# A change to a kernel

A Trainium2 kernel in Tile for eight cores. Each change is traced through the code before it is run; then its result is given, and at the end why.

## The inputs

From the reference program:

~~~python
kernel_name = 'mk_adaln_ffn_d1_seqx_r4_78fc6b'
~~~

The reference program's inputs, by name, type and shape, before any split over the cores:

~~~text
x: bfloat16 [32, 256, 256]
cond_512: bfloat16 [32, 128]
L0_cond_k_aff_w: bfloat16 [256, 128]
L0_cond_k_aff_b: bfloat16 [256]
L0_cond_k_w: bfloat16 [256, 256]
L0_cond_k_b: bfloat16 [256]
L0_cond_o_aff_w: bfloat16 [256, 128]
L0_cond_o_aff_b: bfloat16 [256]
L0_cond_o_w: bfloat16 [256, 256]
L0_cond_o_b: bfloat16 [256]
L0_ffn_router_w: bfloat16 [16, 256]
L0_ffn_gate_up_proj: bfloat16 [16, 256, 512]
L0_ffn_down_proj: bfloat16 [16, 256, 256]
L0_ffn_shared_gate_w: bfloat16 [1024, 256]
L0_ffn_shared_up_w: bfloat16 [1024, 256]
L0_ffn_shared_down_w: bfloat16 [256, 1024]
~~~

## The kernel

This version passes the check below.

~~~python
import concourse.bass as bass
from concourse import mybir
BF = mybir.dt.bfloat16
F32 = mybir.dt.float32
I32 = mybir.dt.int32
U32 = mybir.dt.uint32
ACT = mybir.ActivationFunctionType
OP = mybir.AluOpType
AX = mybir.AxisListType
PE = mybir.EngineType.PE
NB = 23
NPAIR = 12
SLOTS = NPAIR * 128
def input_shard_spec():
    cores = ("core_a", "core_b", "hbm")
    return {"x": (cores, None, None), "cond_512": (cores, None)}
def kernel(tc, ins, outs):
    nc = tc.nc
    with (
        tc.sbuf_pool(name="const", bufs=1) as cp,
        tc.sbuf_pool(name="work", bufs=1) as wp,
        tc.tile_pool(name="dram", bufs=1, space=bass.MemoryType.DRAM) as dp,
        tc.tile_pool(name="ps", bufs=8, space=bass.MemoryType.PSUM) as pp,
    ):
        _body(tc, nc, ins, outs, cp, wp, dp, pp)
def _body(tc, nc, ins, outs, cp, wp, dp, pp):
        x = ins["x"]
        out = outs[0]
        def bank(shape=(128, 512), dt=F32):
            return pp.tile(list(shape), dt, name="bank", tag="bank")
        def after(inst, prev, sync=True):
            tc.add_manual_dep(
                inst.ins,
                prev.ins.name,
                mybir.DependencyInfo(
                    mybir.DependencyClass.Sync if sync else mybir.DependencyClass.NoSync,
                    mybir.DependencyReason.DATA,
                ),
            )
        setup_pool = tc.sbuf_pool(name="setup", bufs=1)
        sp_ = setup_pool.__enter__()
        ip = sp_.tile([128, 1], I32, name="ip")
        nc.gpsimd.iota(ip[:], pattern=[[0, 1]], base=0, channel_multiplier=1)
        iff = cp.tile([128, 128], I32, name="iff")
        nc.gpsimd.iota(iff[:], pattern=[[1, 128]], base=0, channel_multiplier=0)
        pq = sp_.tile([128, 2], I32, name="pq")
        nc.vector.tensor_scalar(pq[:, 0:1], ip[:], 4, None, op0=OP.arith_shift_right)
        nc.vector.tensor_scalar(pq[:, 1:2], ip[:], 15, None, op0=OP.bitwise_and)
        fq = sp_.tile([128, 128], I32, name="fq")
        nc.vector.tensor_scalar(fq[:], iff[:], 4, None, op0=OP.arith_shift_right)
        pf = sp_.tile([128, 3], F32, name="pf")
        nc.vector.tensor_copy(pf[:, 0:1], ip[:])
        nc.vector.tensor_copy(pf[:, 1:3], pq[:])
        ff = cp.tile([128, 128], F32, name="ff")
        nc.vector.tensor_copy(ff[:], iff[:])
        fqf = sp_.tile([128, 128], F32, name="fqf")
        nc.vector.tensor_copy(fqf[:], fq[:])
        ident = cp.tile([128, 128], BF, name="ident")
        nc.vector.tensor_scalar(ident[:], ff[:], pf[:, 0:1], None, op0=OP.is_equal)
        ut = cp.tile([128, 128], BF, name="ut")
        nc.vector.tensor_scalar(ut[:], ff[:], pf[:, 0:1], None, op0=OP.is_gt)
        bdneg = cp.tile([128, 128], BF, name="bdneg")
        nc.vector.tensor_scalar(bdneg[:], fqf[:], pf[:, 1:2], -1.0, op0=OP.is_equal, op1=OP.mult)
        cmask = cp.tile([128, 8], F32, name="cmask")
        nc.vector.tensor_scalar(cmask[:], ff[:, 0:8], pf[:, 1:2], None, op0=OP.is_equal)
        cbias = cp.tile([128, 8], F32, name="cbias")
        nc.vector.tensor_scalar(cbias[:], cmask[:], 30000.0, -30000.0, op0=OP.mult, op1=OP.add)
        hmask = cp.tile([128, 16], BF, name="hmask")
        last_mask = nc.vector.tensor_scalar(hmask[:], ff[:, 0:16], pf[:, 2:3], None, op0=OP.is_equal)
        ones = cp.tile([128, 128], BF, name="ones")
        nc.vector.memset(ones[:], 1.0)
        Kb = wp.tile([128, 8, 16, 64], BF, name="Kb", tag="Kb")
        warm = sp_.tile([128, 1], F32, name="warm")
        eps = cp.tile([128, 1], F32, name="eps")
        nc.vector.memset(eps[:], 1e-8)
        nc.scalar.activation(warm[:], eps[:], ACT.Sqrt)
        cond = sp_.tile([4, 128], BF, name="cond")
        aff = sp_.tile([128, 2, 2, 128], BF, name="aff")
        w_k = sp_.tile([128, 2, 256], BF, name="w_k")
        w_kp = sp_.tile([128, 2, 256], BF, name="w_kp")
        w_o = sp_.tile([128, 2, 256], BF, name="w_o")
        rt = sp_.tile([16, 256], BF, name="rt")
        x_sb = cp.tile([128, 8, 256], BF, name="x_sb")
        affb = sp_.tile([128, 2, 2], BF, name="affb")
        bias = cp.tile([128, 2, 2], BF, name="bias")
        bkp = sp_.tile([128, 2], BF, name="bkp")
        nc.sync.dma_start(out=aff[:, 0], in_=ins["L0_cond_k_aff_w"][:, :].rearrange("(h p) s -> p h s", p=128))
        nc.scalar.dma_start(out=cond[:], in_=ins["cond_512"][:, :])
        nc.scalar.dma_start(out=aff[:, 1], in_=ins["L0_cond_o_aff_w"][:, :].rearrange("(h p) s -> p h s", p=128))
        nc.sync.dma_start(out=x_sb[:, 0:4], in_=x[0:2, :, :].rearrange("b (h p) i -> p (b h) i", p=128))
        nc.scalar.dma_start(out=affb[:, 0, :], in_=ins["L0_cond_k_aff_b"][:].rearrange("(h p) -> p h", p=128))
        for oh in range(2):
            nc.sync.dma_start(
                out=w_kp[:, oh, :],
                in_=ins["L0_cond_k_w"][oh * 128 : (oh + 1) * 128, :].rearrange("(h d) s -> d h s", d=16),
            )
        nc.scalar.dma_start(out=affb[:, 1, :], in_=ins["L0_cond_o_aff_b"][:].rearrange("(h p) -> p h", p=128))
        nc.scalar.dma_start(out=w_k[:], in_=ins["L0_cond_k_w"][:, :].rearrange("(h p) s -> p h s", p=128))
        nc.sync.dma_start(out=w_o[:], in_=ins["L0_cond_o_w"][:, :].rearrange("(h p) s -> p h s", p=128))
        nc.sync.dma_start(out=x_sb[:, 4:8], in_=x[2:4, :, :].rearrange("b (h p) i -> p (b h) i", p=128))
        nc.sync.dma_start(out=rt[:], in_=ins["L0_ffn_router_w"][:, :])
        sg = sp_.tile([128, 8, 256], BF, name="sg")
        su = sp_.tile([128, 8, 256], BF, name="su")
        sd = sp_.tile([128, 2, 1024], BF, name="sd")
        nc.sync.dma_start(out=sg[:], in_=ins["L0_ffn_shared_gate_w"][:, :].rearrange("(c p) h -> p c h", p=128))
        nc.sync.dma_start(out=su[:], in_=ins["L0_ffn_shared_up_w"][:, :].rearrange("(c p) h -> p c h", p=128))
        for n, nm in enumerate(("L0_cond_k_b", "L0_cond_o_b")):
            nc.gpsimd.dma_start(out=bias[:, n, :], in_=ins[nm][:].rearrange("(h p) -> p h", p=128))
        for oh in range(2):
            nc.gpsimd.dma_start(
                out=bkp[:, oh : oh + 1],
                in_=ins["L0_cond_k_b"][oh * 128 : (oh + 1) * 128].rearrange("(h d one) -> d h one", d=16, one=1),
            )
        nc.gpsimd.memset(Kb[:], 0.0)
        wgu = cp.tile([128, 16, 2, 512], BF, name="wgu")
        wdn = cp.tile([128, 16, 2, 256], BF, name="wdn")
        xd = dp.tile([SLOTS, 256], BF, name="xd")
        yds = [dp.tile([SLOTS, 256], BF, name=f"yd{c}") for c in range(2)]
        zero = cp.tile([128, 256], BF, name="zero")
        nc.vector.memset(zero[:], 0.0)
        def transpose_to(dst, srcs):
            b = bank((128, 1024), BF)
            n = 0
            for s in srcs:
                k = s.shape[0]
                nc.tensor.transpose(b[: s.shape[1], n : n + k], s, ident[:k, :k])
                n += k
            return b, n
        def evac(i, o, s):
            if i % 2:
                nc.scalar.copy(o, s)
            else:
                nc.vector.tensor_copy(o, s)
        affT = sp_.tile([128, 512], BF, name="affT")
        condT = sp_.tile([128, 4], BF, name="condT")
        affbf = sp_.tile([128, 2, 2], F32, name="affbf")
        b, n = transpose_to(None, [cond[:], aff[:, 0, 0], aff[:, 0, 1], aff[:, 1, 0], aff[:, 1, 1]])
        nc.vector.tensor_copy(condT[:], b[:, 0:4])
        nc.vector.tensor_copy(affT[:], b[:, 4:516])
        after(nc.vector.tensor_copy(affbf[:], affb[:]), last_mask, False)
        sty_ps = bank()
        for m in range(2):
            for ih in range(2):
                c = (m * 2 + ih) * 4
                nc.tensor.matmul(
                    sty_ps[:, c : c + 4],
                    lhsT=affT[:, (m * 2 + ih) * 128 : (m * 2 + ih + 1) * 128],
                    rhs=condT[:],
                    start=(c == 0),
                    stop=(c == 12),
                    skip_group_check=True,
                )
        sty = cp.tile([128, 2, 2, 4], F32, name="sty")
        nc.vector.tensor_tensor(
            sty[:].rearrange("p a b c -> p (a b) c"),
            sty_ps[:, 0:16].rearrange("p (a c) -> p a c", c=4),
            affbf[:].rearrange("p a b -> p (a b)").unsqueeze(2).to_broadcast([128, 4, 4]),
            op=OP.add,
        )
        sty2 = sp_.tile([128, 2, 2, 4], F32, name="sty2")
        s2 = sp_.tile([128, 2, 2, 2, 4], BF, name="s2")
        nc.vector.tensor_tensor(sty2[:], sty[:], sty[:], op=OP.mult)
        nc.vector.tensor_copy(s2[:, :, :, 0], sty2[:])
        nc.vector.tensor_tensor(s2[:, :, :, 1], sty2[:], s2[:, :, :, 0], op=OP.subtract)
        rT = sp_.tile([128, 2, 16], BF, name="rT")
        dem = cp.tile([128, 3, 2, 4], F32, name="dem")
        def setup_k(prev):
            b, n = transpose_to(None, [w_k[:, oh, ih * 128 : (ih + 1) * 128] for ih in range(2) for oh in range(2)])
            t_ = cp.tile([128, 2, 256], BF, name="wkT")
            after(nc.vector.tensor_copy(t_[:].rearrange("p a b -> p (a b)"), b[:, 0:512]), prev, False)
            pi = fq
            pp2 = sp_.tile([128, 512], F32, name="pp2", tag="wf2")
            pif, pm = pp2[:, 0:128], pp2[:, 128:256]
            nc.vector.tensor_scalar(pi[:], iff[:], 15, 3, op0=OP.bitwise_and, op1=OP.arith_shift_left)
            nc.vector.tensor_copy(pif, pi[:])
            nc.vector.tensor_tensor(pif, pif, fqf[:], op=OP.add)
            nc.vector.tensor_scalar(pm, pif, pf[:, 0:1], None, op0=OP.is_equal)
            d_ps = bank()
            nc.tensor.matmul(
                d_ps[:, 0:8], lhsT=pm, rhs=dem[:, 1].rearrange("p a b -> p (a b)"), start=True, stop=True
            )
            nc.vector.tensor_copy(dem[:, 0].rearrange("p a b -> p (a b)"), d_ps[:, 0:8])
            return t_
        def setup_weight(nm, m, wsrc, pool, fast):
            srcs = [wsrc[:, oh, ih * 128 : (ih + 1) * 128] for ih in range(2) for oh in range(2)]
            if nm == "o":
                srcs += [rt[:, 0:128], rt[:, 128:256]]
            b, n = transpose_to(None, srcs)
            t_ = pool.tile([128, 2, 256], BF, name=f"w{nm}T")
            h2 = sp_.tile([128, 2, 2, 256], BF, name=f"w{nm}2", tag="w2", bufs=2)
            f2 = sp_.tile([128, 512], F32, name=f"w{nm}f", tag="wf2")
            flat = t_[:].rearrange("p a b -> p (a b)")
            nc.vector.tensor_copy(flat, b[:, 0:512])
            if nm == "o":
                nc.vector.tensor_copy(rT[:].rearrange("p a b -> p (a b)"), b[:, 512:544])
            hi = h2[:, 0].rearrange("p a b -> p (a b)")
            lo = h2[:, 1].rearrange("p a b -> p (a b)")
            if fast:
                nc.scalar.activation(hi, flat, ACT.Square)
                nc.vector.tensor_tensor(f2[:], flat, flat, op=OP.mult)
                nc.vector.tensor_tensor(lo, f2[:], hi, op=OP.subtract)
            else:
                nc.scalar.activation(hi, flat, ACT.Square)
                nc.gpsimd.tensor_tensor(f2[:], flat, flat, op=OP.mult)
                nc.gpsimd.tensor_tensor(lo, f2[:], hi, op=OP.subtract)
            var_ps = bank()
            n = 0
            for oh in range(2):
                for ih in range(2):
                    for wl, sl in ((0, 0), (0, 1), (1, 0)):
                        nc.tensor.matmul(
                            var_ps[:, oh * 4 : oh * 4 + 4],
                            lhsT=h2[:, wl, ih, oh * 128 : (oh + 1) * 128],
                            rhs=s2[:, 0 if m < 2 else 1, ih, sl],
                            start=(n == 0),
                            stop=(n == 11),
                            skip_group_check=True,
                        )
                        n += 1
            sq = sp_.tile([128, 8], F32, name="sq", bufs=3)
            nc.scalar.activation(sq[:], var_ps[:, 0:8], ACT.Sqrt, bias=eps[:, 0:1])
            nc.vector.reciprocal(dem[:, m].rearrange("p a b -> p (a b)"), sq[:])
            if nm == "o":
                nc.scalar.activation(warm[:], sq[:, 0:1], ACT.Exp, scale=0.0)
            return t_
        vf = cp.tile([128, 2, 2], F32, name="vf")
        bkpf = cp.tile([128, 2], F32, name="bkpf")
        after(nc.vector.tensor_copy(bkpf[:], bkp[:]), last_mask, False)
        after(nc.vector.tensor_copy(vf[:], bias[:]), last_mask, False)
        sgT = cp.tile([128, 2, 8, 128], BF, name="sgT")
        suT = cp.tile([128, 2, 8, 128], BF, name="suT")
        sdT = cp.tile([128, 8, 256], BF, name="sdT")
        def shared_weights():
            i = 0
            for src, dst in ((sg, sgT), (su, suT)):
                for ih in range(2):
                    b, n = transpose_to(None, [src[:, c, ih * 128 : (ih + 1) * 128] for c in range(8)])
                    evac(i, dst[:, ih].rearrange("p a b -> p (a b)"), b[:])
                    i += 1
            for half in range(2):
                b, n = transpose_to(
                    None, [sd[:, hc, c * 128 : (c + 1) * 128] for c in range(half * 4, half * 4 + 4) for hc in range(2)]
                )
                evac(i, sdT[:, half * 4 : half * 4 + 4].rearrange("p a b -> p (a b)"), b[:])
                i += 1
        Kd = [dp.tile([2, 8, 16, 8, 64], BF, name=f"Kd{c}") for c in range(2)]
        Vd = [dp.tile([8, 2, 128, 128], BF, name=f"Vd{c}") for c in range(2)]
        Ad = [dp.tile([8, 256, 128], BF, name=f"Ad{c}") for c in range(2)]
        hT = cp.tile([128, 2, 1024], BF, name="hT")
        rev = cp.tile([128, 16], F32, name="rev")
        nc.vector.tensor_scalar(rev[:], ff[:, 0:16], -1.0, 16.0, op0=OP.mult, op1=OP.add)
        thr = cp.tile([128, 7], F32, name="thr")
        nc.vector.tensor_scalar(thr[:], ff[:, 0:7], 64.0, 64.0, op0=OP.mult, op1=OP.add)
        e64 = cp.tile([128, 16], F32, name="e64")
        nc.vector.tensor_scalar(e64[:], ff[:, 0:16], 64.0, None, op0=OP.mult)
        c960 = cp.tile([128, 16], F32, name="c960")
        nc.vector.tensor_scalar(c960[:], ff[:, 0:16], -64.0, 960.0, op0=OP.mult, op1=OP.add)
        def project_x(c):
            xh = wp.tile([128, 2, 512], BF, name="xh")
            xl = wp.tile([128, 2, 512], BF, name="xl")
            tbs = []
            for ih in range(2):
                tb = bank((128, 1024), BF)
                for t in range(4):
                    nc.tensor.transpose(
                        tb[:, t * 128 : (t + 1) * 128], x_sb[:, c * 4 + t, ih * 128 : (ih + 1) * 128], ident[:]
                    )
                tbs.append(tb)
            for ih in range(2):
                for b2 in range(2):
                    sl = slice(b2 * 256, (b2 + 1) * 256)
                    s = sty[:, 0, ih, c * 2 + b2 : c * 2 + b2 + 1]
                    nc.scalar.activation(xh[:, ih, sl], tbs[ih][:, sl], ACT.Copy, scale=s)
            return xh, xl, tbs
        def project_k(c, xh):
            Ks = wp.tile([128, 2, 8, 64], BF, name="Ks")
            for oh in range(2):
                kp = bank()
                for ih in range(2):
                    nc.tensor.matmul(kp[:], lhsT=wkTp[:, ih, oh * 128 : (oh + 1) * 128], rhs=xh[:, ih], start=(ih == 0), stop=(ih == 1))
                for b2 in range(2):
                    bb = c * 2 + b2
                    src = kp[:, b2 * 256 : (b2 + 1) * 256].rearrange("p (t g) -> p t g", t=4)
                    dst = Ks[:, oh, b2 * 4 : b2 * 4 + 4]
                    sc, bi = dem[:, 1, oh, bb : bb + 1], bkpf[:, oh : oh + 1]
                    if b2:
                        last = nc.vector.tensor_scalar(dst, src, sc, bi, op0=OP.mult, op1=OP.add)
                    else:
                        nc.scalar.activation(dst, src, ACT.Identity, scale=sc, bias=bi)
                nc.sync.dma_start(
                    out=Kd[c][oh].rearrange("t d h g -> (d h) t g"), in_=Ks[:, oh]
                )
            return last
        def load_kp(c):
            Kp = wp.tile([128, 2, 8, 64], BF, name="Kp", bufs=2)
            nc.sync.dma_start(
                out=Kp[:].rearrange("p o h g -> p o (h g)"), in_=Kd[c][:].rearrange("o t d h g -> (t d) o (h g)")
            )
            return Kp
        def project_v(c, xh, xl, tbs):
            for ih in range(2):
                for b2 in range(2):
                    sl = slice(b2 * 256, (b2 + 1) * 256)
                    s = sty[:, 0, ih, c * 2 + b2 : c * 2 + b2 + 1]
                    nc.vector.scalar_tensor_tensor(
                        xl[:, ih, sl], tbs[ih][:, sl], s, xh[:, ih, sl], op0=OP.mult, op1=OP.subtract
                    )
            Vs = wp.tile([128, 2, 8, 2, 64], BF, name="Vs", bufs=2)
            for oh in range(2):
                vp = bank()
                k = 0
                for ih in range(2):
                    for xx in (xh, xl):
                        vm = nc.tensor.matmul(
                            vp[:], lhsT=wkT[:, ih, oh * 128 : (oh + 1) * 128], rhs=xx[:, ih], start=(k == 0), stop=(k == 3)
                        )
                        if c:
                            after(vm, chain["mm"], False)
                        k += 1
                src = [vp[:, b2 * 256 : (b2 + 1) * 256].rearrange("p (t g) -> p t g", t=4) for b2 in range(2)]
                hi = [Vs[:, oh, b2 * 4 : b2 * 4 + 4, 0] for b2 in range(2)]
                vfl = wp.tile([128, 2, 4, 64], F32, name="vfl")
                for b2 in range(2):
                    bb = c * 2 + b2
                    d = nc.vector.tensor_scalar(
                        vfl[:, b2], src[b2], dem[:, 0, oh, bb : bb + 1], vf[:, 0, oh : oh + 1], op0=OP.mult, op1=OP.add
                    )
                    if c:
                        after(d, chain["qb"], False)
                for b2 in range(2):
                    bb = c * 2 + b2
                    nc.scalar.activation(
                        hi[b2], src[b2], ACT.Identity, scale=dem[:, 0, oh, bb : bb + 1], bias=vf[:, 0, oh : oh + 1]
                    )
                    nc.gpsimd.tensor_tensor(Vs[:, oh, b2 * 4 : b2 * 4 + 4, 1], vfl[:, b2], hi[b2], op=OP.subtract)
                nc.gpsimd.dma_start(
                    out=Vd[c][:, oh].rearrange("t p g -> p t g"), in_=Vs[:, oh].rearrange("p t l g -> p t (l g)")
                )
        def load_vt(c):
            Vt = wp.tile([128, 17, 2, 64], BF, name="Vt", tag="Vt", bufs=2)
            nc.vector.memset(Vt[:, 16], 1.0)
            nc.gpsimd.dma_start(
                out=Vt[:, 0:16].rearrange("p d l g -> p (d l g)"),
                in_=Vd[c][:].rearrange("t o (h d) g -> (t o h) (d g)", h=8),
            )
            return Vt
        def load_kb(c):
            for t in range(8):
                (nc.sync if t < 5 or c else nc.gpsimd).dma_start(
                    out=Kb[t * 16 : (t + 1) * 16, t].rearrange("p (o h) g -> p o (h g)", o=2),
                    in_=Kd[c][:, t].rearrange("o d h g -> d o (h g)"),
                )
        chain = {}
        def attend_s(c, Kp):
            Qb = wp.tile([128, 64, 8, 16], BF, name="Qb", tag="big", bufs=2)
            Kr = Kp[:].rearrange("p o h g -> p (o h) g")
            Kbv = Kb[:].rearrange("p t j g -> p (t j) g")
            m = wp.tile([128, 64], BF, name="m")
            me = wp.tile([128, 64, 16], BF, name="me")
            Q = wp.tile([128, 64, 16], BF, name="Q")
            sps = []
            for h in range(2):
                sp = bank()
                for g in range(32):
                    nc.tensor.matmul(
                        sp[:, g * 16 : (g + 1) * 16],
                        lhsT=Kbv[:, :, h * 32 + g],
                        rhs=Kr[:, :, h * 32 + g],
                        start=(g == 0),
                        stop=(g == 31),
                        skip_group_check=True,
                    )
                sps.append(sp)
            prev = None
            for h in range(2):
                sp = sps[h]
                gs = slice(h * 32, (h + 1) * 32)
                red = nc.vector.tensor_reduce(
                    m[:, gs], sp[:].rearrange("p (g i) -> p g i", i=16), axis=AX.X, op=OP.max
                )
                if prev is not None:
                    after(red, prev, False)
                prev = nc.vector.tensor_tensor(
                    me[:, gs],
                    m[:, gs].unsqueeze(2).to_broadcast([128, 32, 16]),
                    hmask[:].unsqueeze(1).to_broadcast([128, 32, 16]),
                    op=OP.mult,
                )
                mm = nc.tensor.matmul(
                    sp[:],
                    lhsT=bdneg[:],
                    rhs=me[:, gs].rearrange("p g i -> p (g i)"),
                    start=False,
                    stop=True,
                    skip_group_check=True,
                )
                nc.scalar.activation(
                    Q[:, gs].rearrange("p g i -> p (g i)"), sp[:], ACT.Exp, scale=0.25
                )
                for t in (7, 6):
                    nc.scalar.activation(
                        Qb[:, gs, t], sp[:].rearrange("p (g i) -> p g i", i=16), ACT.Exp, scale=0.25, bias=cbias[:, t : t + 1]
                    )
            for h in range(2):
                gs = slice(h * 32, (h + 1) * 32)
                nc.gpsimd.tensor_scalar(Qb[:, gs, 5], Q[:, gs], cmask[:, 5:6], None, op0=OP.mult)
                for t in range(5):
                    d = nc.vector.tensor_scalar(Qb[:, gs, t], Q[:, gs], cmask[:, t : t + 1], None, op0=OP.mult)
                    if t == 0:
                        after(d, prev, False)
            chain["mm"], chain["qb"] = mm, d
            return Qb
        def attend_av(c, Qb, Vt):
            At = wp.tile([128, 16, 2, 64], BF, name="At", bufs=2)
            for g0, gn in ((0, 22), (22, 21), (43, 21)):
                ap_ = bank()
                for g in range(gn):
                    o = g * 17
                    q = Qb[:, g0 + g].rearrange("p t i -> p (t i)")
                    nc.tensor.matmul(
                        ap_[:, o : o + 17], lhsT=q, rhs=Vt[:, :, 0, g0 + g],
                        start=(g == 0), stop=False, skip_group_check=True,
                    )
                    nc.tensor.matmul(
                        ap_[:, o : o + 16], lhsT=q, rhs=Vt[:, 0:16, 1, g0 + g],
                        start=False, stop=(g == gn - 1), skip_group_check=True,
                    )
                av = ap_[:, 0 : gn * 17].rearrange("p (g d) -> p g d", d=17)
                rz = wp.tile([128, 22], F32, name="rz", bufs=2)
                nc.vector.reciprocal(rz[:, 0:gn], av[:, :, 16])
                Af = wp.tile([128, 16, 22], F32, name="Af", bufs=2)
                nc.vector.tensor_tensor(
                    Af[:, :, 0:gn],
                    av[:, :, 0:16].rearrange("p g d -> p d g"),
                    rz[:, 0:gn].unsqueeze(1).to_broadcast([128, 16, gn]),
                    op=OP.mult,
                )
                nc.scalar.copy(At[:, :, 0, g0 : g0 + gn], Af[:, :, 0:gn])
                nc.vector.tensor_tensor(
                    At[:, :, 1, g0 : g0 + gn], Af[:, :, 0:gn], At[:, :, 0, g0 : g0 + gn], op=OP.subtract
                )
            nc.sync.dma_start(
                out=Ad[c][:].rearrange("t (i d) g -> (t i) (d g)", i=16), in_=At[:].rearrange("p d l g -> p (d l g)")
            )
            piece()
            AT = [wp.tile([128, 2, 8, 64], BF, name=f"AT{hh}", bufs=2) for hh in range(2)]
            for hl in range(2):
                for hh in range(2):
                    nc.sync.dma_start(
                        out=AT[hh][:, hl],
                        in_=Ad[c][:, hh * 128 : (hh + 1) * 128, hl * 64 : (hl + 1) * 64].rearrange("t p g -> p t g"),
                    )
            return AT
        def hidden_h(c, AT):
            for oh in range(2):
                hp = bank()
                for b2 in range(2):
                    bb = c * 2 + b2
                    for hh in range(2):
                        nc.tensor.matmul(
                            hp[:, b2 * 256 : (b2 + 1) * 256],
                            lhsT=woS[:, bb, hh, oh * 128 : (oh + 1) * 128],
                            rhs=AT[hh][:, 0, b2 * 4 : b2 * 4 + 4, :],
                            start=(b2 == 0 and hh == 0),
                            stop=(b2 == 1 and hh == 1),
                            skip_group_check=True,
                        )
                for b2 in range(2):
                    bb = c * 2 + b2
                    dst = hT[:, oh, c * 512 + b2 * 256 : c * 512 + (b2 + 1) * 256]
                    src = hp[:, b2 * 256 : (b2 + 1) * 256]
                    sc, bi = dem[:, 2, oh, bb : bb + 1], vf[:, 1, oh : oh + 1]
                    if b2:
                        nc.vector.tensor_scalar(dst, src, sc, bi, op0=OP.mult, op1=OP.add)
                    else:
                        nc.scalar.activation(dst, src, ACT.Identity, scale=sc, bias=bi)
        def hidden_r(c, AT):
            lp = bank()
            for t in range(4):
                bb = c * 2 + t // 2
                n = 0
                for hh in range(2):
                    for al, rl in ((0, 0), (0, 1), (1, 0)):
                        nc.tensor.matmul(
                            lp[:, t * 16 : (t + 1) * 16],
                            lhsT=AT[hh][:, al, 2 * t : 2 * t + 2, :].rearrange("p t g -> p (t g)"),
                            rhs=RW[:, hh, bb, rl],
                            start=(t == 0 and n == 0),
                            stop=False,
                            skip_group_check=True,
                        )
                        n += 1
                for hl in range(2):
                    nc.tensor.matmul(
                        lp[:, t * 16 : (t + 1) * 16],
                        lhsT=ones[0:1, :],
                        rhs=lbr[:, hl],
                        start=False,
                        stop=(t == 3 and hl == 1),
                        skip_group_check=True,
                    )
            L = lp[:, 0:64].rearrange("p (t e) -> p t e", e=16)
            mx = wp.tile([128, 4], F32, name="mx")
            nc.vector.tensor_reduce(mx[:], L, axis=AX.X, op=OP.max)
            eq = wp.tile([128, 4, 16], F32, name="eq")
            for t in range(4):
                nc.vector.scalar_tensor_tensor(
                    eq[:, t], L[:, t], mx[:, t : t + 1], rev[:], op0=OP.is_equal, op1=OP.mult
                )
            idr = wp.tile([128, 4], F32, name="idr")
            nc.vector.tensor_reduce(idr[:], eq[:], axis=AX.X, op=OP.max)
            th = wp.tile([128, 4], F32, name="th")
            nc.scalar.activation(th[:], mx[:], ACT.Tanh, scale=0.5)
            oneh = wp.tile([128, 4, 16], BF, name="oneh")
            nc.vector.tensor_tensor(
                oneh[:],
                rev[:].unsqueeze(1).to_broadcast([128, 4, 16]),
                idr[:].unsqueeze(2).to_broadcast([128, 4, 16]),
                op=OP.is_equal,
            )
            yield
            rp = bank()
            nc.tensor.matmul(
                rp[:, 0:64], lhsT=ut[:], rhs=oneh[:].rearrange("p t e -> p (t e)"), start=True, stop=False, skip_group_check=True
            )
            for t in range(3):
                nc.tensor.matmul(
                    rp[:, (t + 1) * 16 : 64],
                    lhsT=ones[:],
                    rhs=oneh[:, t : t + 1].to_broadcast([128, 3 - t, 16]),
                    start=False,
                    stop=False,
                    skip_group_check=True,
                )
            for t in range(4):
                nc.tensor.matmul(
                    rp[:, 64:80], lhsT=ones[:], rhs=oneh[:, t], start=False, stop=(t == 3), skip_group_check=True
                )
            sc = wp.tile([128, 4], F32, name="sc")
            nc.vector.tensor_scalar(sc[:], th[:], 0.5, 0.5, op0=OP.mult, op1=OP.add)
            xsS = wp.tile([128, 4, 256], BF, name="xsS", tag="me")
            tb = bank((128, 1024), BF)
            for t in range(4):
                for oh in range(2):
                    nc.tensor.transpose(
                        tb[:, t * 256 + oh * 128 : t * 256 + (oh + 1) * 128],
                        hT[:, oh, c * 512 + t * 128 : c * 512 + (t + 1) * 128],
                        ident[:],
                    )
            for t in range(4):
                if t % 2:
                    nc.vector.tensor_scalar(xsS[:, t], tb[:, t * 256 : (t + 1) * 256], sc[:, t : t + 1], None, op0=OP.mult)
                else:
                    nc.scalar.activation(xsS[:, t], tb[:, t * 256 : (t + 1) * 256], ACT.Copy, scale=sc[:, t : t + 1])
            novx = wp.tile([128, 16, 7], F32, name="novx")
            nc.vector.tensor_tensor(
                novx[:],
                rp[:, 64:80].unsqueeze(2).to_broadcast([128, 16, 7]),
                thr[:].unsqueeze(1).to_broadcast([128, 16, 7]),
                op=OP.is_gt,
            )
            nov = wp.tile([128, 16], F32, name="nov")
            nc.vector.tensor_reduce(nov[:], novx[:], axis=AX.X, op=OP.add)
            rpe = wp.tile([128, 4, 16], F32, name="rpe")
            rpv = rp[:, 0:64].rearrange("p (t e) -> p t e", e=16)
            nc.vector.tensor_tensor(rpe[:], rpv, e64[:].unsqueeze(1).to_broadcast([128, 4, 16]), op=OP.add)
            inc = wp.tile([128, 16], F32, name="inc")
            nc.vector.tensor_tensor_scan(inc[:], nov[:], nov[:], 0.0, op0=OP.add, op1=OP.bypass)
            ovd = wp.tile([128, 16], F32, name="ovd")
            nc.vector.tensor_tensor(ovd[:], inc[:], nov[:], op=OP.subtract)
            nc.vector.scalar_tensor_tensor(ovd[:], ovd[:], 64.0, c960[:], op0=OP.mult, op1=OP.add)
            osel = wp.tile([128, 4, 16], F32, name="osel")
            nc.vector.scalar_tensor_tensor(
                osel[:], rpv, 64.0, ovd[:].unsqueeze(1).to_broadcast([128, 4, 16]), op0=OP.is_ge, op1=OP.mult
            )
            nc.vector.tensor_tensor(osel[:], osel[:], rpe[:], op=OP.add)
            nc.vector.tensor_tensor(osel[:], osel[:], oneh[:], op=OP.mult)
            slot = wp.tile([128, 4], U32, name="slot", bufs=2)
            with nc.allow_low_precision(reason="one nonzero small integer per row"):
                chain["slot"] = nc.vector.tensor_reduce(slot[:], osel[:], axis=AX.X, op=OP.add)
            scat = []
            for t in range(4):
                d = nc.gpsimd.indirect_dma_start(
                    out=xd[:, :],
                    out_offset=bass.IndirectOffsetOnAxis(ap=slot[:, t : t + 1], axis=0),
                    in_=xsS[:, t],
                    in_offset=None,
                )
                for p in scat:
                    tc.declare_no_dep(d.ins, p.ins, reason="distinct slots")
                scat.append(d)
            ovx = wp.tile([1, 7, 16], F32, name="ovx")
            nc.vector.tensor_tensor(
                ovx[:],
                inc[0:1].unsqueeze(1).to_broadcast([1, 7, 16]),
                ff[0:1, 0:7].unsqueeze(2).to_broadcast([1, 7, 16]),
                op=OP.is_le,
            )
            ove = wp.tile([1, 7], F32, name="ove")
            nc.vector.tensor_reduce(ove[:], ovx[:], axis=AX.X, op=OP.add)
            ovi = wp.tile([1, 7], I32, name="ovi", bufs=2)
            nc.vector.tensor_scalar(ovi[:], ove[:], 15.0, None, op0=OP.min)
            xb = qp.tile([128, NPAIR, 256], BF, name="xb")
            for q in range(3):
                d = nc.gpsimd.dma_start(
                    out=xb[:, q * 4 : q * 4 + 4],
                    in_=xd[q * 512 : (q + 1) * 512, :].rearrange("(n p) h -> p n h", p=128),
                )
                for s in scat:
                    after(d, s)
            yield xb, slot, ovi
        def shared(c):
            a = qp.tile([128, 8, 512], BF, name="a", tag="a")
            for f in range(8):
                gp = bank()
                up = bank()
                for src, ps in ((sgT, gp), (suT, up)):
                    for ih in range(2):
                        nc.tensor.matmul(
                            ps[:], lhsT=src[:, ih, f], rhs=hT[:, ih, c * 512 : (c + 1) * 512], start=(ih == 0), stop=(ih == 1)
                        )
                s = qp.tile([128, 512], BF, name="sil", bufs=2)
                nc.scalar.activation(s[:], gp[:], ACT.Silu)
                mu = nc.vector.tensor_tensor(a[:, f], up[:], s[:], op=OP.mult)
                if f == 3:
                    sl = yield
                if f == 4:
                    after(mu, sl, False)
            shr = wp.tile([128, 4, 256], F32, name="shr", tag="At", bufs=2)
            for t in range(0, 4, 2):
                dp_ = bank()
                for t2 in range(2):
                    for f in range(8):
                        nc.tensor.matmul(
                            dp_[:, t2 * 256 : (t2 + 1) * 256],
                            lhsT=a[:, f, (t + t2) * 128 : (t + t2 + 1) * 128],
                            rhs=sdT[:, f],
                            start=(t2 == 0 and f == 0),
                            stop=(t2 == 1 and f == 7),
                            skip_group_check=True,
                        )
                nc.vector.tensor_tensor(
                    shr[:, t : t + 2],
                    dp_[:].rearrange("p (a b) -> p a b", a=2),
                    x_sb[:, c * 4 + t : c * 4 + t + 2],
                    op=OP.add,
                )
            yield shr
        def shared_tail(c, pre, mine, h, aa, ygs):
            a = aa[:, h]
            o = c * 512 + h * 256
            for f in range(8):
                gp = bank()
                for k, src in enumerate((sgT, suT)):
                    for ih in range(2):
                        nc.tensor.matmul(
                            gp[:, k * 256 : (k + 1) * 256],
                            lhsT=src[:, ih, f],
                            rhs=hT[:, ih, o : o + 256],
                            start=(k == 0 and ih == 0),
                            stop=(k == 1 and ih == 1),
                            skip_group_check=True,
                        )
                s = qp.tile([128, 512], BF, name="sil", bufs=2)
                nc.scalar.activation(s[:, 0:256], gp[:, 0:256], ACT.Silu)
                nc.vector.tensor_tensor(a[:, f], gp[:, 256:512], s[:, 0:256], op=OP.mult)
            for t in range(h * 2, h * 2 + 2):
                nc.vector.tensor_tensor(pre[:, t], x_sb[:, c * 4 + t], ygs[t], op=OP.add)
            dp_ = bank()
            for t2 in range(2):
                for f in range(8):
                    nc.tensor.matmul(
                        dp_[:, t2 * 256 : (t2 + 1) * 256],
                        lhsT=a[:, f, t2 * 128 : (t2 + 1) * 128],
                        rhs=sdT[:, f],
                        start=(t2 == 0 and f == 0),
                        stop=(t2 == 1 and f == 7),
                        skip_group_check=True,
                    )
            nc.vector.tensor_tensor(
                mine[:, h * 2 : h * 2 + 2],
                dp_[:].rearrange("p (a b) -> p a b", a=2),
                pre[:, h * 2 : h * 2 + 2],
                op=OP.add,
            )
        def stage(c, ovi):
            a = wp.tile([128, 8, 16, 64], BF, name=f"wst{c}", tag="Kb")
            flat = a[:].rearrange("p a b c -> p (a b c)")
            views = [flat[:, k * 1536 : (k + 1) * 1536] for k in range(5)]
            for k in range(2):
                b = wp.tile([128, 17, 2, 64], BF, name=f"wsu{c}{k}", tag="Vt", bufs=2)
                views.append(b[:].rearrange("p a b c -> p (a b c)")[:, 0:1536])
            res = []
            for k in range(NB - 16):
                eng, et = (nc.gpsimd, mybir.EngineType.Pool) if k % 2 else (nc.vector, mybir.EngineType.DVE)
                e = nc.values_load(ovi[0:1, k : k + 1], engines=[et], min_val=0, max_val=15)
                gu = views[k][:, 0:1024].rearrange("p (k f) -> p k f", k=2)
                dn = views[k][:, 1024:1536].rearrange("p (k f) -> p k f", k=2)
                eng.tensor_copy(views[k][:, 0:1024].unsqueeze(1), wgu[:, bass.ds(e, 1)].rearrange("p e k f -> p e (k f)"))
                eng.tensor_copy(views[k][:, 1024:1536].unsqueeze(1), wdn[:, bass.ds(e, 1)].rearrange("p e k f -> p e (k f)"))
                res.append((gu, dn))
            return res
        def experts(c, xb, slot, ovi):
            st = stage(c, ovi)
            yd = yds[c]
            xTs = {}
            acts = {}
            ybs = {}
            def wg(k, kh, f0):
                return wgu[:, k, kh, f0 : f0 + 128] if k < 16 else st[k - 16][0][:, kh, f0 : f0 + 128]
            def wd(k, fh):
                return wdn[:, k, fh] if k < 16 else st[k - 16][1][:, fh]
            def flip(h):
                tb = bank((128, 1024), BF)
                for kh in range(2):
                    for j in range(4):
                        o = kh * 512 + j * 128
                        nc.tensor.transpose(tb[:, o : o + 128], xb[:, h * 4 + j, kh * 128 : (kh + 1) * 128], ident[:])
                xT = wp.tile([128, 2, 512], BF, name="xT", tag="xh" if h % 2 == 0 else "xl")
                flat = xT[:].rearrange("p a b -> p (a b)")
                if h % 2 == 0:
                    nc.scalar.copy(flat, tb[:])
                else:
                    nc.vector.tensor_copy(flat, tb[:])
                xTs[h] = xT
            def gate_up(q):
                xT = xTs[q // 2]
                n = min(4, NB - q * 4)
                gb = bank()
                ub = bank()
                for ps, half in ((gb, 0), (ub, 1)):
                    for j in range(n):
                        for fh in range(2):
                            for kh in range(2):
                                o = (q % 2) * 256 + j * 64
                                nc.tensor.matmul(
                                    ps[:, fh * 256 + j * 64 : fh * 256 + (j + 1) * 64],
                                    lhsT=wg(q * 4 + j, kh, half * 256 + fh * 128),
                                    rhs=xT[:, kh, o : o + 64],
                                    start=(fh == 0 and j == 0 and kh == 0),
                                    stop=(fh == 1 and j == n - 1 and kh == 1),
                                    skip_group_check=True,
                                )
                nn = n * 64
                s = qp.tile([128, 2, 256], BF, name="esil", bufs=2)
                nc.scalar.activation(
                    s[:, :, 0:nn], gb[:].rearrange("p (f n) -> p f n", f=2)[:, :, 0:nn], ACT.Silu
                )
                a = qp.tile([128, 2, 256], BF, name="ea", bufs=2)
                nc.vector.tensor_tensor(
                    a[:, :, 0:nn], ub[:].rearrange("p (f n) -> p f n", f=2)[:, :, 0:nn], s[:, :, 0:nn], op=OP.mult
                )
                acts[q] = a
            def down(q):
                a = acts[q]
                n = min(4, NB - q * 4)
                yp = bank()
                for j in range(n):
                    for fh in range(2):
                        nc.tensor.matmul(
                            yp[(j % 2) * 64 : (j % 2) * 64 + 64, (j // 2) * 256 : (j // 2 + 1) * 256],
                            lhsT=a[:, fh, j * 64 : (j + 1) * 64],
                            rhs=wd(q * 4 + j, fh),
                            start=(j // 2 == 0 and fh == 0),
                            stop=(j >= n - 2 and fh == 1),
                            skip_group_check=True,
                        )
                if q % 2 == 0:
                    ybs[q // 2] = qp.tile([128, 4, 256], BF, name="yb", bufs=2)
                yb = ybs[q // 2]
                o = (q % 2) * 2
                dst = yb[:, o : o + 2].rearrange("p a b -> p (a b)")
                eng = (nc.vector.tensor_copy, nc.scalar.copy)[q % 2]
                if n == 4:
                    eng(dst, yp[:])
                else:
                    nc.vector.tensor_copy(yb[:, o], yp[:, 0:256])
                    nc.scalar.copy(yb[0:64, o + 1], yp[0:64, 256:512])
                if q % 2 == 1:
                    r0 = (q // 2) * 512
                    if n == 4:
                        nc.sync.dma_start(out=yd[r0 : r0 + 512, :].rearrange("(n p) h -> p n h", p=128), in_=yb[:])
                    else:
                        nc.sync.dma_start(out=yd[r0 : r0 + 384, :].rearrange("(n p) h -> p n h", p=128), in_=yb[:, 0:3])
                        nc.sync.dma_start(out=yd[r0 + 384 : r0 + 448, :], in_=yb[0:64, 3])
            flip(0)
            flip(1)
            gate_up(0)
            for q in range(NPAIR // 2 - 1):
                if q == 0:
                    gate_up(1)
                else:
                    if q == 1:
                        flip(2)
                    gate_up(q + 1)
                down(q)
            down(NPAIR // 2 - 1)
        def combine(c, slot, base, dst):
            ygs = [gather(c, slot, t) for t in range(4)]
            for t in range(4):
                nc.vector.tensor_tensor(dst[:, t], base[:, t], ygs[t], op=OP.add)
        def gather(c, slot, t):
                yg = qp.tile([128, 256], BF, name="yg", bufs=4)
                chain["yg"] = nc.gpsimd.indirect_dma_start(
                    out=yg[:],
                    out_offset=None,
                    in_=yds[c][0 : NB * 64, :],
                    in_offset=bass.IndirectOffsetOnAxis(ap=slot[:, t : t + 1], axis=0),
                )
                return yg[:]
        def load_sd():
            nc.sync.dma_start(out=sd[:], in_=ins["L0_ffn_shared_down_w"][:, :].rearrange("(c p) f -> p c f", p=128))
        def load_gu(e):
            nc.sync.dma_start(
                out=wgu[:, e : e + 2], in_=ins["L0_ffn_gate_up_proj"][e : e + 2].rearrange("e (k p) f -> p (e k) f", p=128)
            )
        def load_dn(e):
            nc.sync.dma_start(
                out=wdn[:, e : e + 4], in_=ins["L0_ffn_down_proj"][e : e + 4].rearrange("e (k p) f -> p (e k) f", p=128)
            )
        def fill(h):
            r = slice(h * 768, (h + 1) * 768)
            nc.sync.dma_start(
                out=xd[r, :].rearrange("(p n) h -> p n h", n=6),
                in_=zero[:].unsqueeze(1).to_broadcast([128, 6, 256]),
            )
        bulk = [lambda: load_sd(), lambda: load_gu(0), lambda: load_dn(0), lambda: load_gu(2), lambda: load_gu(4)]
        bulk += [lambda: load_dn(4), lambda: fill(0), lambda: load_gu(6), lambda: fill(1), lambda: load_gu(8)]
        bulk += [lambda: load_dn(8), lambda: load_gu(10), lambda: load_dn(12), lambda: load_gu(12), lambda: load_gu(14)]
        bulk.reverse()
        def piece():
            if bulk:
                bulk.pop()()
        sp_order = tc.manual_schedule(engines={mybir.EngineType.SP})
        sp_order.__enter__()
        for _ in range(3):
            piece()
        x0 = project_x(0)
        wkTp = setup_weight("p", 1, w_kp, cp, True)
        kev = project_k(0, x0[0])
        piece()
        Kp0 = load_kp(0)
        load_kb(0)
        piece()
        wkT = setup_k(kev)
        woT = setup_weight("o", 2, w_o, sp_, False)
        project_v(0, *x0)
        piece()
        Vt0 = load_vt(0)
        x1 = project_x(1)
        project_k(1, x1[0])
        Kp1 = load_kp(1)
        Q0 = attend_s(0, Kp0)
        load_kb(1)
        project_v(1, *x1)
        piece()
        Vt1 = load_vt(1)
        shared_weights()
        A0 = attend_av(0, Q0, Vt0)
        for _ in range(5):
            piece()
        woS = cp.tile([128, 4, 2, 256], BF, name="woS")
        for bb in range(4):
            for hh in range(2):
                nc.vector.tensor_scalar(woS[:, bb, hh], woT[:, hh], sty[:, 1, hh, bb : bb + 1], None, op0=OP.mult)
        rdf = sp_.tile([128, 2, 4, 16], F32, name="rdf")
        rdh = sp_.tile([128, 2, 2, 64], BF, name="rdh")
        for oh in range(2):
            for bb in range(4):
                nc.vector.tensor_scalar(rdf[:, oh, bb], rT[:, oh], dem[:, 2, oh, bb : bb + 1], None, op0=OP.mult)
            f = rdf[:, oh].rearrange("p a b -> p (a b)")
            nc.vector.tensor_copy(rdh[:, oh, 0], f)
            nc.vector.tensor_tensor(rdh[:, oh, 1], f, rdh[:, oh, 0], op=OP.subtract)
        RW = cp.tile([128, 2, 4, 2, 16], BF, name="RW")
        RWf = sp_.tile([128, 2, 4, 16], F32, name="RWf")
        rw_ps = bank()
        for hh in range(2):
            for k, (oh, hl) in enumerate(((0, 0), (0, 1), (1, 0), (1, 1))):
                nc.tensor.matmul(
                    rw_ps[:, hh * 64 : (hh + 1) * 64],
                    lhsT=w_o[:, oh, hh * 128 : (hh + 1) * 128],
                    rhs=rdh[:, oh, hl],
                    start=(hh == 0 and k == 0),
                    stop=(hh == 1 and k == 3),
                    skip_group_check=True,
                )
        for hh in range(2):
            for bb in range(4):
                c = hh * 64 + bb * 16
                nc.vector.tensor_scalar(RWf[:, hh, bb], rw_ps[:, c : c + 16], sty[:, 1, hh, bb : bb + 1], None, op0=OP.mult)
            nc.vector.tensor_copy(RW[:, hh, :, 0], RWf[:, hh])
            nc.vector.tensor_tensor(RW[:, hh, :, 1], RWf[:, hh], RW[:, hh, :, 0], op=OP.subtract)
        lb_ps = bank()
        for oh in range(2):
            nc.tensor.matmul(
                lb_ps[0:1, 0:16], lhsT=bias[:, 1, oh : oh + 1], rhs=rT[:, oh], start=(oh == 0), stop=(oh == 1)
            )
        lbr = cp.tile([1, 2, 16], BF, name="lbr")
        lbf = sp_.tile([1, 16], F32, name="lbf")
        nc.vector.tensor_copy(lbf[:], lb_ps[0:1, 0:16])
        nc.vector.tensor_copy(lbr[:, 0], lbf[:])
        nc.vector.tensor_tensor(lbr[:, 1], lbf[:], lbr[:, 0], op=OP.subtract)
        Q1 = attend_s(1, Kp1)
        wsil = cp.tile([128, 1], BF, name="wsil")
        nc.scalar.activation(wsil[:], Q1[:, 63, 7, 0:1], ACT.Silu)
        setup_pool.__exit__(None, None, None)
        post_pool = tc.sbuf_pool(name="post", bufs=1, reuse_waits="tile")
        qp = post_pool.__enter__()
        hidden_h(0, A0)
        A1 = attend_av(1, Q1, Vt1)
        while bulk:
            piece()
        sp_order.__exit__(None, None, None)
        r0 = hidden_r(0, A0)
        s0 = shared(0)
        next(r0)
        next(s0)
        d0 = next(r0)
        shr0 = s0.send(chain["slot"])
        hidden_h(1, A1)
        r1 = hidden_r(1, A1)
        next(r1)
        d1 = next(r1)
        experts(0, *d0)
        mine0 = wp.tile([128, 4, 256], BF, name="mine0", tag="AT0", bufs=2)
        combine(0, d0[1], shr0, mine0)
        every = [wp.tile([128, 8, 1024], BF, name=f"every{c}", tag="big", bufs=2) for c in range(2)]
        ev1 = every[1][:].rearrange("p r (h f) -> p r h f", h=2)
        of = out[:, :, :].rearrange("(r c b) (h p) i -> c p r (b h) i", r=8, c=2, p=128)
        with tc.collective(
            replica_groups=[list(range(8))], shared_outs=[every[0][:], ev1[:, :, 0], ev1[:, :, 1]], sems=3
        ) as cc:
            def bcast(dst, src, sem):
                cc.remote_dma_broadcast_einops(dst, src, remote_sem=sem, repeat="R p f -> S p R f")
            def stores(c, dst, ts, sem, engs):
                cc.wait_inc(sem, 16, acquire=[dst])
                ev = dst.rearrange("p r (t i) -> p r t i", i=256)
                for k, t in enumerate(ts):
                    d = engs[k % len(engs)].dma_start(out=of[c][:, :, t], in_=ev[:, :, k])
                    if c == 0 and k:
                        after(d, chain["yg"])
            bcast(every[0][:], mine0[:].rearrange("p a b -> p (a b)"), cc.sems[0])
            experts(1, *d1)
            pre = wp.tile([128, 4, 256], F32, name="pre", tag="At", bufs=2)
            ygs = [gather(1, d1[1], t) for t in range(4)]
            stores(0, every[0][:], (0, 1, 2, 3), cc.sems[0], (nc.sync,))
            mine1 = wp.tile([128, 4, 256], BF, name="mine1", tag="AT1", bufs=2)
            aa = qp.tile([128, 2, 8, 256], BF, name="aa", tag="a")
            for h in range(2):
                shared_tail(1, pre, mine1, h, aa, ygs)
                bcast(ev1[:, :, h], mine1[:, h * 2 : h * 2 + 2].rearrange("p a b -> p (a b)"), cc.sems[1 + h])
            for h in range(2):
                stores(1, ev1[:, :, h], (h * 2, h * 2 + 1), cc.sems[1 + h], (nc.sync, nc.scalar))
        post_pool.__exit__(None, None, None)
~~~

## The check

Each version is built for the chip and then run in the instruction-level simulator with its race detector on. The run must end, and the outputs must be finite and agree with the reference within bounds. A version can fail by a data race, a semaphore race, a deadlock, NaN or inf, wrong values, a read of memory that it has not written, or a refusal by the build. The simulator fills memory that was never written with NaN and refuses most reads of bytes that still belong to an earlier tile. Tile gives a tile its slot at its first write; tiles of one tag take their slots in the order in which the code first writes them, while other ready work may be reordered; a deadlock over slots is found when the kernel is built. The race detector takes semaphore waits and drains, with what follows from them, as order. Queue order serves between TensorE's matmuls and transposes, except in the row-tile case below; on another engine it does not order a compute instruction's write after an earlier compute instruction's read, whatever the distance. It also counts as data races, when nothing orders them, two engines on one PSUM bank and 32-partition quadrant, reads included; two matmuls from different row tiles of one tiling mode into one bank and quadrant; and two Pool instructions in which different Q7 cores both read or both write the same 16 partitions, the cores being counted from each operand's start partition. A wait on an engine's compute instruction covers its earlier compute instructions. Most reads of SBUF or PSUM bytes last written under another tensor's name are refused, padding included.

## Change 1, to the kernel above

~~~diff
--- before.py
+++ after.py
@@ -1,5 +1,6 @@
 import concourse.bass as bass
 from concourse import mybir
+from concourse.libnrt import PhysicalAddress, get_dma_mask_from_physical, logical_to_physical_core_id
 BF = mybir.dt.bfloat16
 F32 = mybir.dt.float32
 I32 = mybir.dt.int32
@@ -930,25 +931,41 @@
         with tc.collective(
             replica_groups=[list(range(8))], shared_outs=[every[0][:], ev1[:, :, 0], ev1[:, :, 1]], sems=3
         ) as cc:
-            def bcast(dst, src, sem):
-                cc.remote_dma_broadcast_einops(dst, src, remote_sem=sem, repeat="R p f -> S p R f")
-            def stores(c, dst, ts, sem, engs):
-                cc.wait_inc(sem, 16, acquire=[dst])
-                ev = dst.rearrange("p r (t i) -> p r t i", i=256)
-                for k, t in enumerate(ts):
-                    d = engs[k % len(engs)].dma_start(out=of[c][:, :, t], in_=ev[:, :, k])
-                    if c == 0 and k:
-                        after(d, chain["yg"])
-            bcast(every[0][:], mine0[:].rearrange("p a b -> p (a b)"), cc.sems[0])
+            def core_of(logical, node):
+                return logical_to_physical_core_id(logical, node, trn_type="TRN2")
             experts(1, *d1)
             pre = wp.tile([128, 4, 256], F32, name="pre", tag="At", bufs=2)
             ygs = [gather(1, d1[1], t) for t in range(4)]
-            stores(0, every[0][:], (0, 1, 2, 3), cc.sems[0], (nc.sync,))
             mine1 = wp.tile([128, 4, 256], BF, name="mine1", tag="AT1", bufs=2)
             aa = qp.tile([128, 2, 8, 256], BF, name="aa", tag="a")
             for h in range(2):
                 shared_tail(1, pre, mine1, h, aa, ygs)
-                bcast(ev1[:, :, h], mine1[:, h * 2 : h * 2 + 2].rearrange("p a b -> p (a b)"), cc.sems[1 + h])
-            for h in range(2):
-                stores(1, ev1[:, :, h], (h * 2, h * 2 + 1), cc.sems[1 + h], (nc.sync, nc.scalar))
+            parts = [(every[0][:], mine0[:])] + [(ev1[:, :, h], mine1[:, h * 2 : h * 2 + 2]) for h in range(2)]
+            for arm in tc.SwitchCoreId([mybir.EngineType.Pool], n=256):
+                rank = arm.logical % 8
+                first = arm.logical - rank
+                root = core_of(first, arm.node_id_4)
+                pa = PhysicalAddress.from_phys(root)
+                mask = get_dma_mask_from_physical(arm.pa.phys, root)
+                for (dst, src), sem in zip(parts, cc.sems):
+                    cc.remote_dma(
+                        dst[:, rank],
+                        src.rearrange("p a b -> p (a b)"),
+                        remote_sem=sem,
+                        pid=pa.pnc,
+                        routing_id=pa.rid,
+                        dma_engine_mask=mask,
+                    )
+                if rank == 0:
+                    total = sum(
+                        get_dma_mask_from_physical(core_of(first + r, arm.node_id_4), root).bit_count() for r in range(8)
+                    )
+                    for (dst, src), sem in zip(parts, cc.sems):
+                        cc.wait_inc(sem, total, acquire=[dst])
+            for k, (dst, src) in enumerate(parts):
+                ev = dst.rearrange("p r (t i) -> p r t i", i=256)
+                t0 = (0, 0, 2)[k]
+                for t in range(ev.shape[2]):
+                    eng = nc.scalar if t % 2 else nc.sync
+                    eng.dma_start(out=of[min(k, 1)][:, :, t0 + t], in_=ev[:, :, t])
         post_pool.__exit__(None, None, None)
~~~

### Trace

1. The diff, hunk by hunk.
 - Import: adds `PhysicalAddress`, `get_dma_mask_from_physical`, `logical_to_physical_core_id`.
 - Removed: `bcast` and `stores`, with three `cc.wait_inc(sem, 16, acquire=[dst])` that every core ran, three `cc.remote_dma_broadcast_einops`, and the stores to `of` with their `after(d, chain["yg"])`.
 - Kept: `experts(1, *d1)`, `pre`, `ygs`, `mine1`, `aa`, both `shared_tail` calls. The mine0 send moves behind them.
 - Added: `parts`, three (dst, src) pairs over `every[0]`, `ev1`, `mine0`, `mine1`.
 - Added: `tc.SwitchCoreId([Pool], n=256)` with three `cc.remote_dma` per arm, addressed to `root`, and `cc.wait_inc(sem, total, acquire=[dst])` only under `if rank == 0:`.
 - Added: eight stores from `every` to `of` after the switch, on `nc.sync` and `nc.scalar`, under no condition.

2. Shapes of the sends. `every[0][:]` is [128, 8, 1024], so `dst[:, rank]` is [128, 1024]; `mine0[:]` is [128, 4, 256] and rearranges to [128, 1024]. `ev1[:, :, h]` is [128, 8, 512], so `dst[:, rank]` is [128, 512]; `mine1[:, 0:2]` and `mine1[:, 2:4]` give [128, 512]. All are bf16. Arm 0 has rank 0, first 0. Arm 101 has rank 5, first 96. Arm 255 has rank 7, first 248. The slice index is a Python number between 0 and 7, inside the axis of 8. Sources and destinations are in SBUF, which a DMA may reach. Closed by the equal shapes.

3. Shapes of the stores. For k = 0, `dst.rearrange("p r (t i) -> p r t i", i=256)` has t = 4, and `t0 = 0`, so `of[0][:, :, 0..3]`. For k = 1, t = 2, `t0 = 0`, `of[1][:, :, 0..1]`. For k = 2, `t0 = 2`, `of[1][:, :, 2..3]`. Each side is [128, 8, 256]. The eight pieces cover both c and all four (b h) once each. `sync` and `scalar` alternate by t. No overlap, no missing piece.

4. Semaphore counts on the root. The old wait was 16 per semaphore. Now `total` sums `get_dma_mask_from_physical(core, root).bit_count()` over the eight ranks, and each sender uses the mask from the same function with its own physical core and the same root. If a remote DMA posts one increment per engine in its mask, the sum of the senders' engines is what arrives. The body of that builder call is not printed, so the increment per engine is not shown here; the two sides are at least formed from the same expression. Each of the three sends has its own semaphore through `zip(parts, cc.sems)`, and `sems=3` gives three. No two of the three share a count. No fault is shown.

5. Could the root stall waiting for itself? Within the rank 0 arm the three sends stand before the waits, so its own part is already issued on Pool. The other seven ranks run their sends in their own arms without waiting for anything of the root's that is printed. The ready handshake inside `tc.collective` is not printed. The printed lines show no cycle.

6. Sources before their sends. `mine0` is written by `combine(0, ...)` ahead of the collective; `mine1` by `nc.vector.tensor_tensor(mine[:, h * 2 : h * 2 + 2], ...)` in `shared_tail` for h = 0 and 1. Both halves precede the switch in the code and are read under their own tile names, so Tile has the dependency. `mine0` lives in tag `AT0` with bufs=2 and nothing later takes that tag. Closed by those writes.

7. Who writes `every` on each core? The only writers of `every` in the new text are the remote DMAs with `dst[:, rank]`. Their target is set by `pid=pa.pnc, routing_id=pa.rid`, and `pa = PhysicalAddress.from_phys(root)`, with `root = core_of(first, arm.node_id_4)`. For ranks 0 to 7 of one group `first` is the same, so `root` is the same core: rank 0.
 - Rank 0 receives rows 0 to 7 of all three destinations.
 - Rank 3 sends row 3 into rank 0's SBUF. Its own `every[0]` and `every[1]` receive nothing.
 - Rank 7 sends row 7 to rank 0; likewise nothing arrives locally.
 The old `bcast` had `repeat="R p f -> S p R f"`, a delivery to every receiver, and every core waited before it stored.

8. Do the stores run on ranks 1 to 7? The loop `for k, (dst, src) in enumerate(parts):` is indented to the same level as `for arm in tc.SwitchCoreId(...)`, outside all arms. It is traced once for all cores. There is no condition on rank, and the switch covers only the Pool engine while the stores are on sync and scalar. So rank 3 executes `nc.sync.dma_start(out=of[0][:, :, 0], in_=ev[:, :, 0])` on its own `every[0]`.

9. What lies in those bytes on rank 3? `every0` and `every1` are `tag="big", bufs=2`, the slots earlier used by `Qb = wp.tile([128, 64, 8, 16], BF, name="Qb", tag="big", bufs=2)`. Qb is 64 * 8 * 16 * 2 = 16,384 bytes per partition; `every` is 8 * 1024 * 2 = 16,384 bytes. The two slots match exactly, so every byte that the store reads on rank 3 was last written as the softmax weights of `attend_s`. No write under the name `every0` or `every1` happens on that core. The check refuses most reads of bytes last written under another tensor's name.

10. Could Tile's bookkeeping save it? The trace does see `cc.remote_dma(dst[:, rank], ...)` and `acquire=[dst]`, so the build may order the stores after the switch. Ordering does not put bytes in SBUF: in the arm of rank 3 the DMA lands on another core and no `wait_inc` is run. The stores still read stale Qb data there.

11. Could the failure look different? If the reads were let through, ranks 1 to 7 would store exponentials into their `out`, finite but wrong. The refusal of the read comes ahead of any comparison. Should only rank 0's output be compared, the refused read on the others still stands.

12. Remaining places. The removed `after(d, chain["yg"])` only delayed old stores behind the gathers; the new stores come behind the switch, which follows `ygs` in the code. Moving the mine0 send later touches speed. On the root the stores follow `wait_inc(..., acquire=[dst])` for each destination, so the data has been waited for. No space grows: no new tile.

13. Weighing. The certain fault on every schedule is steps 7 to 9: seven of eight cores read `every` without ever having received it, in slots that still hold Qb. The unseen increments of step 4 and the builder's acceptance of the 256-arm switch are only possibilities. The forecast is a refused read of another tile's data.

Verdict before the run: it reads memory that it has not written, or goes out of bounds (chance of passing: 7 in 100).

### Result

The version read memory that it had not written, or went out of bounds.

~~~text
concourse.bass_interp.WorkerFailure: Worker process crashed during simulation: 7 (exit code 1)
Worker 7 raised RuntimeError: Attempt to read data for sbuf tensor every0_1876 (id: 189) accessed memory that's potentially conflicting with
- Qb_417 (line 356, id: 79)
~~~

## Trying a fix

Steps 7 to 9 found this fault. Worker 7 is rank 6; `every0_1876` (id 189) is its unfilled `every[0]`, and `Qb_417` (line 356, id 79) the earlier holder of that `big` slot. All cores store, so all need deliveries and counts; root-only stores would leave seven outputs unwritten.

~~~diff
--- before.py
+++ after.py
@@ -945,22 +945,19 @@
                 rank = arm.logical % 8
                 first = arm.logical - rank
-                root = core_of(first, arm.node_id_4)
-                pa = PhysicalAddress.from_phys(root)
-                mask = get_dma_mask_from_physical(arm.pa.phys, root)
+                cores = [core_of(first + r, arm.node_id_4) for r in range(8)]
                 for (dst, src), sem in zip(parts, cc.sems):
-                    cc.remote_dma(
-                        dst[:, rank],
-                        src.rearrange("p a b -> p (a b)"),
-                        remote_sem=sem,
-                        pid=pa.pnc,
-                        routing_id=pa.rid,
-                        dma_engine_mask=mask,
-                    )
-                if rank == 0:
-                    total = sum(
-                        get_dma_mask_from_physical(core_of(first + r, arm.node_id_4), root).bit_count() for r in range(8)
-                    )
-                    for (dst, src), sem in zip(parts, cc.sems):
-                        cc.wait_inc(sem, total, acquire=[dst])
+                    for peer in cores:
+                        pa = PhysicalAddress.from_phys(peer)
+                        cc.remote_dma(
+                            dst[:, rank],
+                            src.rearrange("p a b -> p (a b)"),
+                            remote_sem=sem,
+                            pid=pa.pnc,
+                            routing_id=pa.rid,
+                            dma_engine_mask=get_dma_mask_from_physical(arm.pa.phys, peer),
+                        )
+                total = sum(get_dma_mask_from_physical(core, cores[rank]).bit_count() for core in cores)
+                for (dst, src), sem in zip(parts, cc.sems):
+                    cc.wait_inc(sem, total, acquire=[dst])
             for k, (dst, src) in enumerate(parts):
                 ev = dst.rearrange("p r (t i) -> p r t i", i=256)
~~~

Each core now receives rows 0 to 7 of all three destinations, and each arm announces its own receiver's total before the stores. No tile is added. The risks are the count per mask bit, which no printed line shows, masks for pairs other than those with the root, and 24 sends per arm over 256 arms. The first version was built and reached the stores, which makes a pass more likely than not. Chance of passing: 62 in 100.

The patched version passed the check.

The run confirms that with rows and counts for every core the stores read delivered data, and that the simulator accepts a total of one per mask bit for each receiver; the patched version was not run on a chip. The fault is cured. It gives up the sends to one root: each arm now makes 24 sends, not three.

## Why change 1 failed

The rule is the check's: most reads of SBUF or PSUM bytes last written under another tensor's name are refused, this store's among them. Before the change every core received the broadcast, and its stores waited through `acquire=[dst]` for the count, so `every` was filled wherever it was read. Stores after the join wait for the largest count over the arms, up to which the join pads the others; padding moves a count but brings no rows.

By the code, a chip would store stale attention weights into `out` on seven cores (not run); which core's `out` is compared is not printed.

The trace in hindsight. Step 7, with steps 8 and 9, decided it. The numbers hold on recount: arm 101 gives rank 5 and first 96, eight stores, 16,384 bytes on both sides.

Step 10 is misleading where it says "no `wait_inc` is run": the call executes nothing on rank 0 either; the stores after the join wait for a count that the join pads. Step 1's "that every core ran" has the same flaw. Step 5 need not rest on the sends standing before the waits, since the call holds no engine. None of this changes the finding.

Step 4 left the count per engine open, on an unprinted body. The patched version forms each receiver's `total` from the same mask function as its senders use, and the simulator accepts that count. Step 13's doubt about the 256-arm switch is settled likewise: the build accepts it.

To carry over. When a broadcast becomes a send to one root core, check that each core that later reads the receive buffer has had the bytes it reads written under that buffer's name, by a send or by itself. On a core that received nothing, the slot still holds whatever was there before, here an earlier tile.
